# A change to a kernel

A Trainium2 kernel in Tile for eight cores. Each change is traced through the code before it is run; then its result is given, and at the end why.

## The inputs

From the reference program:

~~~python
kernel_name = 'mk_perceiver_d1_seqx_r4_db39cf'
~~~

The reference program's inputs, by name, type and shape, before any split over the cores:

~~~text
x: bfloat16 [1, 256, 1024]
ctx_4096: bfloat16 [1, 4096, 1024]
L0_xattn_Wq: bfloat16 [1024, 4096]
L0_xattn_Wk: bfloat16 [1024, 512]
L0_xattn_Wv: bfloat16 [1024, 512]
L0_xattn_Wo: bfloat16 [4096, 1024]
L0_attn_qkv_w: bfloat16 [12288, 1024]
L0_attn_out_w: bfloat16 [1024, 4096]
L0_attn_gate_w: bfloat16 [4096, 1024]
L0_attn_norm_w: bfloat16 [4096]
L0_ffn_A: bfloat16 [4, 16, 1024]
L0_ffn_B: bfloat16 [4, 1024, 16]
L0_ffn_Wr: bfloat16 [4, 1024]
~~~

## The kernel

This version passes the check below.

~~~python
import math
import numpy as np
import ml_dtypes
import concourse.bass as bass
from concourse import mybir
BF = mybir.dt.bfloat16
F32 = mybir.dt.float32
ACT = mybir.ActivationFunctionType
ALU = mybir.AluOpType
CORES = ("core_a", "core_b", "hbm")
def input_shard_spec():
    return {
        "ctx_4096": (None, CORES, None),
        "L0_xattn_Wq": (None, CORES),
        "L0_xattn_Wo": (CORES, None),
        "L0_attn_qkv_w": (CORES, None),
        "L0_attn_out_w": (None, CORES),
        "L0_attn_gate_w": (CORES, None),
        "L0_attn_norm_w": (CORES,),
    }
def _decay_table():
    H = 32
    base = 1.0 / 2.0 ** (8.0 / H)
    factor = 1.0 - 1 / (32 - 1 + 1e-05) + 1e-05
    slope = base ** (np.arange(H) + 1.0) * factor
    f = np.concatenate([np.arange(256), np.arange(128)])
    diff = f[None, :] - np.arange(128)[:, None]
    d = np.where(diff >= 0, np.exp(-slope[:, None, None] * np.maximum(diff, 0)), 0.0)
    d = d.reshape(8, 4, 128, 384).transpose(0, 2, 1, 3).reshape(8, 128, 4 * 384)
    return np.ascontiguousarray(d).astype(ml_dtypes.bfloat16)
def kernel(tc, ins, outs):
    nc = tc.nc
    x = ins["x"][0]
    ctx = ins["ctx_4096"][0]
    Wq, Wk, Wv, Wo = (ins["L0_xattn_" + n] for n in ("Wq", "Wk", "Wv", "Wo"))
    qkv_w, out_w, gate_w, norm_w = (ins["L0_attn_" + n] for n in ("qkv_w", "out_w", "gate_w", "norm_w"))
    A, B, Wr = (ins["L0_ffn_" + n] for n in ("A", "B", "Wr"))
    out = outs[0][0]
    cbf = np.zeros((128, 256), np.float32)
    cbf[:, :128] = np.eye(128)
    cbf[:, 128:] = 1.0
    cst_bf = nc.inline_tensor(cbf.astype(ml_dtypes.bfloat16), name="cst_bf")
    a = np.arange(128)
    cst_m = nc.inline_tensor(((a[:, None] % 32 == a[None, :] % 32) * 0.25).astype(np.float32), name="cst_m")
    cst_d = nc.inline_tensor(_decay_table(), name="cst_d")
    from contextlib import ExitStack
    with ExitStack() as es:
        E = es.enter_context
        pool = E(tc.sbuf_pool(name="main", bufs=1))
        pp = E(tc.sbuf_pool(name="pt", bufs=6))
        sm = E(tc.sbuf_pool(name="small", bufs=1))
        phase = ExitStack()
        bank = [phase.enter_context(tc.psum_pool(name="pa", bufs=8))]
        def T(name, shape, dt=BF, p=None, tag=None):
            return (p or pool).tile(shape, dt, name=name, tag=tag or name)
        def PT():
            return bank[0].tile([128, 1024], BF, name="t", tag="t")
        def PF():
            return bank[0].tile([128, 512], F32, name="t", tag="t")
        E(tc.manual_schedule(engines={mybir.EngineType.PE, mybir.EngineType.Activation, mybir.EngineType.DVE}))
        pid = nc.gpsimd.partition_id()
        cb = T("cb", [128, 256])
        xs = T("xs", [128, 2, 1024], tag="xs")
        cx = T("cx", [128, 4, 1024])
        wk = T("wk", [128, 8, 512])
        wv = T("wv", [128, 8, 512])
        wkg = T("wkg", [128, 8, 128])
        wvg = T("wvg", [128, 8, 128])
        wq = T("wq", [128, 8, 512])
        wo = T("wo", [128, 4, 1024])
        nat = T("nat", [128, 16, 1024])
        ow = T("ow", [128, 8, 512])
        nw = T("nw", [128, 4])
        dt_ = T("dt", [128, 4, 384])
        mm = T("mm", [128, 128], F32)
        aw = T("aw", [68, 1024])
        bnat = T("bnat", [128, 8, 64])
        xown = T("xown", [128, 256])
        cr = ctx.rearrange("(p k) c -> p k c", k=4)
        wkr = Wk.rearrange("(k p) n -> p k n", p=128)
        wvr = Wv.rearrange("(k p) n -> p k n", p=128)
        nc.sync.dma_start(out=cx[:, 0, :], in_=cr[:, 0, :])
        nc.scalar.dma_start(out=cb[:], in_=cst_bf[:, :])
        nc.sync.dma_start(out=cx[:, 1, :], in_=cr[:, 1, :])
        nc.scalar.dma_start(out=cx[:, 2, :], in_=cr[:, 2, :])
        nc.sync.dma_start(out=cx[:, 3, :], in_=cr[:, 3, :])
        nc.scalar.dma_start(out=wk[:, 0:4, :], in_=wkr[:, 0:4, :])
        nc.sync.dma_start(out=wk[:, 4:8, :], in_=wkr[:, 4:8, :])
        nc.sync.dma_start(out=xs[:], in_=x.rearrange("(p t) c -> p t c", t=2))
        for i in range(2):
            nc.sync.dma_start(out=wv[:, 4 * i : 4 * i + 4, :], in_=wvr[:, 4 * i : 4 * i + 4, :])
        nc.sync.dma_start(out=wq[:], in_=Wq.rearrange("(k p) n -> p k n", p=128))
        warm = sm.tile([128, 1], F32, name="warm")
        nc.gpsimd.memset(warm[:], 0.0)
        nc.scalar.activation(out=warm[:], in_=warm[:], func=ACT.Exp)
        g = pid // 2
        gs = nc.gpsimd.snap(g * 128)
        nc.gpsimd.tensor_copy(out=wkg[:], in_=wk[:, :, bass.ds(gs, 128)])
        nc.gpsimd.tensor_copy(out=wvg[:], in_=wv[:, :, bass.ds(gs, 128)])
        def late_loads(after):
            pid_sp = nc.sync.partition_id()
            SYNC = mybir.DependencyInfo(mybir.DependencyClass.Sync, mybir.DependencyReason.DATA)
            def late(eng, o, i):
                d = eng.dma_start(out=o, in_=i)
                tc.add_manual_dep(d.ins, after.ins.name, SYNC, reason="bulk loads behind the K/V exchange")
            qr = qkv_w.rearrange("(b p) c -> p b c", p=128)
            late(nc.sync, wo[:], Wo.rearrange("(h p) n -> p h n", p=128))
            for i in range(3):
                late(nc.sync, nat[:, 4 * i : 4 * i + 4, :], qr[:, 4 * i : 4 * i + 4, :])
            late(nc.sync, nat[:, 12:16, :], gate_w.rearrange("(b p) c -> p b c", p=128))
            late(nc.sync, ow[:], out_w.rearrange("(k p) n -> p k n", p=128))
            late(nc.sync, aw[0:64, :], A.rearrange("e r c -> (e r) c"))
            late(nc.sync, aw[64:68, :], Wr[:, :])
            late(nc.sync, mm[:], cst_m[:, :])
            for e in range(4):
                late(nc.sync, bnat[:, :, e * 16 : e * 16 + 16], B[e].rearrange("(k p) r -> p k r", p=128))
            with nc.allow_non_contiguous_dma(reason="512 gains"):
                late(nc.sync, nw[:], norm_w.rearrange("(h p) -> p h", p=128))
            late(nc.sync, dt_[:].rearrange("p h f -> p (h f)"), cst_d[bass.ds(pid_sp, 1), :, :].rearrange("o p f -> p (o f)"))
            xo = x[bass.ds(pid_sp * 32, 32), :].rearrange("(p t) (q n) -> q t p n", t=2, q=4)
            for q in range(4):
                for t in range(2):
                    late(nc.sync, xown[q * 32 + t * 16 : q * 32 + t * 16 + 16, :], xo[q, t])
        ident = cb[:, 0:128]
        ones = cb[:, 128:256]
        mhalf = T("mhalf", [128, 1], F32, sm)
        nc.gpsimd.memset(mhalf[:], -0.5)
        kb = T("kb", [128, 8, 512])
        vb = T("vb", [128, 8, 4, 128])
        kr = T("kr", [128, 8, 512])
        vr = T("vr", [128, 8, 512])
        y1 = T("y1", [128, 4, 2, 256], tag="y")
        y1r = T("y1r", [128, 8, 256])
        ho = T("ho", [128, 8, 32])
        hT = T("hT", [128, 8, 256])
        y2 = T("y2", [128, 4, 2, 256], tag="y")
        y2r = T("y2r", [128, 8, 256])
        ss = T("ss", [128, 8], F32)
        ssr = T("ssr", [128, 8], F32)
        ex = T("ex", [128, 2, 68], F32)
        exr = T("exr", [32, 8, 68], F32)
        fo = T("fo", [128, 256])
        far = T("far", [128, 8, 256])
        cc = E(
            tc.collective(
                replica_groups=[list(range(8))],
                shared_outs=[kr[:], vr[:], y1r[:], hT[:], y2r[:], ssr[:], exr[:], far[:]],
                sems=10,
            )
        )
        def xchg(k, dst, src, **kw):
            inc = cc.remote_dma_broadcast_einops(dst, src, remote_sem=cc.sems[k], **kw)
            cc.wait_inc(cc.sems[k], inc, acquire=[dst])
        def ln_rows(src, dst, n):
            st = sm.tile([128, 2, 6], F32, name="st%d" % n)
            mv = sm.tile([128, 2], F32, name="mv%d" % n)
            rs = sm.tile([128, 1], F32, name="rs%d" % n)
            for h in range(2):
                nc.vector.bn_stats(out=st[:, h, :], in_=src[:, h * 512 : h * 512 + 512])
            nc.vector.bn_aggr(out=mv[:], in_=st[:].rearrange("p a b -> p (a b)"))
            nc.vector.tensor_scalar(out=rs[:], in0=mv[:, 1:2], scalar1=1e-5, scalar2=None, op0=ALU.add)
            nc.gpsimd.tensor_tensor(out=rs[:], in0=rs[:], in1=mhalf[:], op=ALU.pow)
            nc.vector.tensor_scalar(out=dst, in0=src, scalar1=mv[:, 0:1], scalar2=rs[:], op0=ALU.subtract, op1=ALU.mult)
        xn = T("xn", [128, 2, 1024], tag="xn")
        xT = T("xT", [128, 8, 2, 128], tag="xT")
        cT = T("cT", [128, 8, 4, 128], tag="cT")
        for k in range(4):
            tp = PT()
            for j in range(8):
                nc.tensor.transpose(tp[:, j * 128 : j * 128 + 128], cx[:, k, j * 128 : j * 128 + 128], ident)
            (nc.scalar.copy if k % 2 else nc.vector.tensor_copy)(out=cT[:, :, k, :], in_=tp[:].rearrange("p (j n) -> p j n", j=8))
        ks = [PF() for _ in range(4)]
        def k_mm(gi, j):
            nc.tensor.matmul(ks[gi][:], lhsT=wk[:, j, gi * 128 : gi * 128 + 128], rhs=cT[:, j].rearrange("p k n -> p (k n)"), start=j == 0, stop=j == 7)
        for j in range(4):
            for gi in range(4):
                k_mm(gi, j)
        for gi in range(4):
            for j in range(4, 8):
                k_mm(gi, j)
            nc.vector.tensor_copy(out=kb[:, 2 * gi, :], in_=ks[gi][:])
            nc.scalar.copy(out=kb[:, 2 * gi + 1, :], in_=ks[gi][:])
        xchg(0, kr[:], kb[:], rearrange="R p S f -> S p R f")
        for t in range(2):
            ln_rows(xs[:, t, :], xn[:, t, :], t)
        vb2 = vb[:].rearrange("p (g u) k d -> p g u k d", u=2)
        def v_rows(k):
            f = PF()
            for j in range(8):
                nc.tensor.matmul(f[:], lhsT=cT[:, j, k, :], rhs=wv[:, j, :], start=j == 0, stop=j == 7)
            fv = f[:].rearrange("p (g d) -> p g d", g=4)
            nc.vector.tensor_copy(out=vb2[:, :, 0, k, :], in_=fv)
            nc.scalar.copy(out=vb2[:, :, 1, k, :], in_=fv)
        for k in range(3):
            v_rows(k)
        for t in range(2):
            tp = PT()
            for j in range(8):
                nc.tensor.transpose(tp[:, j * 128 : j * 128 + 128], xn[:, t, j * 128 : j * 128 + 128], ident)
            (nc.scalar.copy if t % 2 else nc.vector.tensor_copy)(out=xT[:, :, t, :], in_=tp[:].rearrange("p (j n) -> p j n", j=8))
        v_rows(3)
        xchg(1, vr[:], vb[:].rearrange("p s k d -> p s (k d)"), rearrange="R p S f -> S p R f")
        late_loads(cc.last_trigger)
        qT = T("qT", [128, 1024])
        for u in range(2):
            f = PF()
            for h in range(2):
                for j in range(8):
                    nc.tensor.matmul(f[:, h * 256 : h * 256 + 256], lhsT=wq[:, j, (2 * u + h) * 128 : (2 * u + h) * 128 + 128], rhs=xT[:, j].rearrange("p t n -> p (t n)"), start=j == 0, stop=j == 7)
            (nc.scalar.copy, nc.vector.tensor_copy)[u](out=qT[:, u * 512 : u * 512 + 512], in_=f[:])
        kl = T("kl", [128, 256])
        vl = T("vl", [128, 256])
        f = PF()
        for j in range(8):
            nc.tensor.matmul(f[:, 0:256], lhsT=wkg[:, j, :], rhs=xT[:, j].rearrange("p t n -> p (t n)"), start=j == 0, stop=j == 7)
        nc.vector.tensor_copy(out=kl[:], in_=f[:, 0:256])
        f = PF()
        for t in range(2):
            for j in range(8):
                nc.tensor.matmul(f[:, t * 128 : t * 128 + 128], lhsT=xT[:, j, t, :], rhs=wvg[:, j, :], start=j == 0, stop=j == 7)
        nc.vector.tensor_copy(out=vl[:], in_=f[:, 0:256])
        ktiles = [(kl, kl[:, t * 128 : t * 128 + 128], vl[:, t * 128 : t * 128 + 128]) for t in range(2)]
        for k in range(4):
            for r in range(8):
                ktiles.append((kr, kr[:, r, k * 128 : k * 128 + 128], vr[:, r, k * 128 : k * 128 + 128]))
        NK = len(ktiles)
        scale = 1.0 / math.sqrt(128.0)
        phase.close()
        phase = ExitStack()
        po = E(tc.psum_pool(name="po", bufs=1, side="right", reuse_waits="tile"))
        ps = phase.enter_context(tc.psum_pool(name="ps", bufs=3, reuse_waits="tile"))
        o = [po.tile([128, 512], F32, name="o%d" % u) for u in range(2)]
        pts = []
        acc = T("acc", [128, 2, 1024])
        def scores(j):
            s = ps.tile([128, 1024], F32, name="s", tag="s")
            for u in range(2):
                nc.tensor.matmul(s[:, u * 512 : u * 512 + 512], lhsT=ktiles[j][1], rhs=qT[:, u * 512 : u * 512 + 512], start=True, stop=True)
            p = pp.tile([128, 1024], BF, name="p", tag="p")
            nc.scalar.activation(out=p[:], in_=s[:], func=ACT.Exp, scale=scale)
            pts.append(p)
            if j < 32:
                gi, r = divmod(j, 8)
                if r == 1:
                    nc.vector.tensor_add(out=acc[:, min(gi, 1), :], in0=pts[j - 1][:], in1=p[:])
                elif r > 1:
                    nc.vector.tensor_add(out=acc[:, min(gi, 1), :], in0=acc[:, min(gi, 1), :], in1=p[:])
                    if r == 7 and 0 < gi < 3:
                        nc.vector.tensor_add(out=acc[:, 0, :], in0=acc[:, 0, :], in1=acc[:, min(gi, 1), :])
        def av(j):
            for u in range(2):
                nc.tensor.matmul(o[u][:], lhsT=ktiles[j][2], rhs=pts[j][:, u * 512 : u * 512 + 512], start=j == 0, stop=j == NK - 1)
        wT = {k: T("wT_" + k, [128, 4, 1024], tag=t) for k, t in (("q", "cx"), ("k", "cT"), ("v", "wk"), ("g", "wv"))}
        KIND = [("qkv"[b % 3], b // 3) for b in range(12)] + [("g", h) for h in range(4)]
        owT = T("owT", [128, 4, 1024], tag="vb")
        ORDER = [2, 5, 8, 11, 0, 1, 12, 3, 4, 13, 6, 7, 14, 9, 10, 15, 16, 17, 18, 19]
        def wt_block(b, cp):
            tp = PT()
            if b < 16:
                for j in range(8):
                    nc.tensor.transpose(tp[:, j * 128 : j * 128 + 128], nat[:, b, j * 128 : j * 128 + 128], ident)
                dst = wT[KIND[b][0]][:, KIND[b][1], :]
            else:
                for j in range(8):
                    nc.tensor.transpose(tp[:, j * 128 : j * 128 + 128], ow[:, j, (b - 16) * 128 : (b - 16) * 128 + 128], ident)
                dst = owT[:, b - 16, :]
            cp(out=dst, in_=tp[:])
        CP = (nc.vector.tensor_copy, nc.scalar.copy)
        oT = T("oT", [128, 4, 2, 128])
        oS = T("oS", [128, 1024])
        rl = sm.tile([128, 8], F32, name="rl")
        rb = sm.tile([128, 8], BF, name="rb")
        scores(0)
        scores(1)
        for j in range(2, NK):
            scores(j)
            av(j - 2)
        phase.close()
        phase = E(ExitStack())
        bank[0] = phase.enter_context(tc.psum_pool(name="pc", bufs=6, reuse_waits="tile"))
        l = PF()
        av(NK - 2)
        for n, src in enumerate((acc[:, 0, :], acc[:, 1, :], pts[32][:], pts[33][:])):
            for c in range(8):
                nc.tensor.matmul(l[:, n * 8 + c : n * 8 + c + 1], lhsT=src[:, c * 128 : c * 128 + 128], rhs=ones[:, 0:1], start=True, stop=True)
        av(NK - 1)
        nc.vector.tensor_reduce(out=rl[:], in_=l[:, 0:32].rearrange("p (n c) -> p c n", n=4), axis=mybir.AxisListType.X, op=ALU.add)
        with nc.allow_low_precision("weights in bf16"):
            nc.vector.reciprocal(out=rb[:], in_=rl[:])
        for u in range(2):
            nc.scalar.copy(out=oS[:, u * 512 : u * 512 + 512], in_=o[u][:])
        nblk = 0
        for u in range(2):
            R = PF()
            for c in range(4):
                nc.tensor.matmul(R[:, c * 128 : c * 128 + 128], lhsT=rb[:, 4 * u + c : 4 * u + c + 1].to_broadcast([128, 128]), rhs=ident, start=True, stop=True)
            nc.vector.tensor_mul(out=oT[:].rearrange("p h t n -> p (h t n)")[:, u * 512 : u * 512 + 512], in0=R[:], in1=oS[:, u * 512 : u * 512 + 512])
        for _ in range(2):
            wt_block(ORDER[nblk], CP[1])
            nblk += 1
        def project_and_send(lhs, w, y, yr, k):
            for u in range(2):
                for t in range(2):
                    s = PF()
                    for h in range(4):
                        nc.tensor.matmul(s[:], lhsT=lhs(h, t), rhs=w[:, h, u * 512 : u * 512 + 512], start=h == 0, stop=h == 3)
                    CP[t](out=y[:, 2 * u : 2 * u + 2, t, :], in_=s[:].rearrange("p (q n) -> p q n", q=2))
                xchg(k + u, yr[64 * u : 64 * u + 64], y[:, 2 * u : 2 * u + 2].rearrange("p q t n -> p (q t) n"), rearrange="R (S p) j n -> S (j p) R n")
        project_and_send(lambda h, t: oT[:, h, t, :], wo, y1, y1r, 2)
        for n in range(4):
            wt_block(ORDER[nblk], CP[n % 2])
            nblk += 1
        epsr = sm.tile([128, 3], F32, name="epsr")
        nc.gpsimd.memset(epsr[:], 0.0)
        nc.gpsimd.memset(epsr[:, 1:2], 1e-5)
        def row_stats(src, n):
            st = sm.tile([128, 6], F32, name="bst%d" % n)
            mv = sm.tile([128, 3], F32, name="bmv%d" % n)
            va = sm.tile([128, 1], F32, name="bva%d" % n)
            rs = sm.tile([128, 1], F32, name="brs%d" % n)
            f = PF()
            nc.tensor.matmul(f[:, 0:3], lhsT=mm[:], rhs=epsr[:], start=True, stop=False)
            nc.vector.bn_stats(out=st[:], in_=src)
            nc.vector.bn_aggr(out=mv[:, 0:2], in_=st[:])
            nc.vector.scalar_tensor_tensor(out=mv[:, 1:2], in0=mv[:, 0:1], scalar=mv[:, 0:1], in1=mv[:, 1:2], op0=ALU.mult, op1=ALU.add)
            nc.vector.tensor_scalar(out=mv[:, 2:3], in0=mv[:, 0:1], scalar1=-1.0, scalar2=None, op0=ALU.mult)
            nc.tensor.matmul(f[:, 0:3], lhsT=mm[:], rhs=mv[:], start=False, stop=True)
            nc.vector.tensor_scalar(out=va[:], in0=f[:, 0:1], scalar1=f[:, 2:3], scalar2=f[:, 1:2], op0=ALU.mult, op1=ALU.add)
            nc.gpsimd.tensor_tensor(out=rs[:], in0=va[:], in1=mhalf[:], op=ALU.pow)
            return f[:, 0:1], va, rs
        def sum_sources(yr, extra):
            f = PF()
            for r in range(8):
                nc.tensor.matmul(f[:, 0:256], lhsT=ident, rhs=yr[:, r, :], start=r == 0, stop=r == 7 and extra is None)
            if extra is not None:
                nc.tensor.matmul(f[:, 0:256], lhsT=ident, rhs=extra, start=False, stop=True)
            return f
        f = sum_sources(y1r, xown[:])
        x1 = T("x1", [128, 256], F32)
        nc.vector.tensor_copy(out=x1[:], in_=f[:, 0:256])
        me1, va1, rs1 = row_stats(x1[:], 1)
        h1 = T("h1", [128, 256])
        for n in range(3):
            wt_block(ORDER[nblk], nc.scalar.copy)
            nblk += 1
        nc.vector.tensor_scalar(out=h1[:], in0=x1[:], scalar1=me1, scalar2=rs1[:], op0=ALU.subtract, op1=ALU.mult)
        tp = PT()
        for b in range(2):
            nc.tensor.transpose(tp[:, b * 128 : b * 128 + 128], h1[:, b * 128 : b * 128 + 128], ident)
        for b in range(2):
            CP[0](
                out=ho[:].rearrange("c (q b) (p t) -> c b q t p", b=2, t=2)[:, b],
                in_=tp[:, b * 128 : b * 128 + 128].rearrange("c (q t p) -> c q t p", q=4, t=2),
            )
        xchg(4, hT[:], ho[:].rearrange("c k i -> c (k i)"), repeat="R p f -> S p R f")
        hv = hT[:].rearrange("c r (k i) -> c r k i", k=8)
        n = 0
        while nblk < 14:
            wt_block(ORDER[nblk], CP[n % 2])
            nblk += 1
            n += 1
        awm = sm.tile([68, 1], F32, name="awm")
        nc.vector.tensor_reduce(out=awm[:], in_=aw[:], axis=mybir.AxisListType.X, op=ALU.add)
        nc.vector.tensor_scalar(out=awm[:], in0=awm[:], scalar1=1.0 / 1024, scalar2=None, op0=ALU.mult)
        awc = T("awc", [68, 1024])
        nc.vector.tensor_scalar(out=awc[:], in0=aw[:], scalar1=awm[:], scalar2=None, op0=ALU.subtract)
        awT = T("awT", [128, 8, 68])
        tp = PT()
        for j in range(8):
            nc.tensor.transpose(tp[:, j * 68 : j * 68 + 68], awc[:, j * 128 : j * 128 + 128], ident[0:68, 0:68])
        nc.vector.tensor_copy(out=awT[:].rearrange("p j n -> p (j n)"), in_=tp[:, 0 : 8 * 68])
        bT = T("bT", [64, 8, 128])
        tp = PT()
        for j in range(8):
            nc.tensor.transpose(tp[0:64, j * 128 : j * 128 + 128], bnat[:, j, :], ident)
        nc.scalar.mul(out=bT[:].rearrange("p j n -> p (j n)"), in_=tp[0:64, :], mul=4.0)
        w2 = T("w2", [128, 4, 68])
        f = PF()
        for h in range(4):
            for j in range(8):
                nc.tensor.matmul(f[:, h * 68 : h * 68 + 68], lhsT=ow[:, j, h * 128 : h * 128 + 128], rhs=awT[:, j, :], start=j == 0, stop=j == 7)
        nc.vector.tensor_copy(out=w2[:].rearrange("p h n -> p (h n)"), in_=f[:, 0 : 4 * 68])
        hx = T("hx", [128, 8, 32])
        nc.gpsimd.tensor_copy(out=hx[:].rearrange("c k (t p) -> c k t p", t=2), in_=ho[:].rearrange("c k (p t) -> c k t p", t=2))
        f = PF()
        for j in range(8):
            nc.tensor.matmul(f[0:32, 0:68], lhsT=hx[:, j, :], rhs=awT[:, j, :], start=j == 0, stop=j == 7)
        sd1 = sm.tile([32, 1], F32, name="sd1")
        nc.vector.tensor_mul(out=sd1[:], in0=va1[0:32, :], in1=rs1[0:32, :])
        xa = T("xa", [32, 68], F32)
        nc.vector.tensor_scalar(out=xa[:], in0=f[0:32, 0:68], scalar1=sd1[:], scalar2=None, op0=ALU.mult)
        hc = T("hc", [128, 8, 256], tag="xn")
        nc.vector.tensor_copy(out=hc[:, 0:4, :].rearrange("c k (r i) -> c k r i", r=8), in_=hv[:, :, 0:4, :].rearrange("c r k i -> c k r i"))
        nc.gpsimd.tensor_copy(out=hc[:, 4:8, :].rearrange("c k (r i) -> c k r i", r=8), in_=hv[:, :, 4:8, :].rearrange("c r k i -> c k r i"))
        vs = T("vs", [128, 2, 512], tag="wkg")
        wv3 = wT["v"][:].rearrange("c b (k n) -> c b k n", k=8)
        def v_proj():
            for nt in range(2):
                f = PF()
                for j in range(8):
                    nc.tensor.matmul(f[:], lhsT=hc[:, j, nt * 128 : nt * 128 + 128], rhs=wv3[:, :, j, :], start=j == 0, stop=j == 7)
                nc.scalar.activation(out=vs[:, nt, :], in_=f[:], func=ACT.Silu)
        gt = T("gt", [128, 4, 256])
        GT = T("GT", [128, 4, 256], tag="wvg")
        nwh = sm.tile([128, 4], F32, name="nwh")
        nc.vector.tensor_scalar(out=nwh[:], in0=nw[:], scalar1=0.5, scalar2=None, op0=ALU.mult)
        sq = T("sq", [128, 4, 256], tag="oS")
        qk = T("qk", [128, 4, 2, 256], tag="xT")
        sT = T("sT", [128, 4, 384], tag="acc")
        def proj(b, dst):
            kind, hh = KIND[b]
            for j in range(8):
                nc.tensor.matmul(dst, lhsT=wT[kind][:, hh, j * 128 : j * 128 + 128], rhs=hv[:, :, j, :], start=j == 0, stop=j == 7)
        for h in range(4):
            s = PF()
            proj(3 * h, s[:, 0:256])
            proj(3 * h + 1, s[:, 256:512])
            nc.scalar.activation(out=qk[:, h].rearrange("p a n -> p (a n)"), in_=s[:], func=ACT.Silu)
            if h == 0:
                v_proj()
            s = PF()
            proj(12 + h, s[:, 0:256])
            nc.scalar.activation(out=gt[:, h, :], in_=s[:, 0:256], func=ACT.Tanh, scale=0.5)
            nc.vector.tensor_scalar(out=gt[:, h, :], in0=gt[:, h, :], scalar1=1.0, scalar2=nwh[:, h : h + 1], op0=ALU.add, op1=ALU.mult)
            for n in range(2 if nblk < 20 else 0):
                wt_block(ORDER[nblk], CP[0])
                nblk += 1
            f = PF()
            nc.tensor.matmul(f[:, 0:256], lhsT=qk[:, h, 1, 0:128], rhs=qk[:, h, 0, :], start=True, stop=True)
            nc.tensor.matmul(f[:, 256:384], lhsT=qk[:, h, 1, 128:256], rhs=qk[:, h, 0, 128:256], start=True, stop=True)
            nc.vector.tensor_mul(out=sT[:, h, :], in0=f[:, 0:384], in1=dt_[:, h, :])
            f = PF()
            nc.tensor.matmul(f[:, 0:256], lhsT=vs[:, 0, h * 128 : h * 128 + 128], rhs=sT[:, h, 0:256], start=True, stop=False)
            nc.tensor.matmul(f[:, 128:256], lhsT=vs[:, 1, h * 128 : h * 128 + 128], rhs=sT[:, h, 256:384], start=False, stop=True)
            nc.scalar.activation(out=sq[:, h, :], in_=f[:, 0:256], func=ACT.Square)
            nc.vector.tensor_mul(out=GT[:, h, :], in0=f[:, 0:256], in1=gt[:, h, :])
        f = PF()
        for t in range(2):
            for h in range(4):
                nc.tensor.matmul(f[:, t : t + 1], lhsT=sq[:, h, t::2], rhs=ones[:, 0:1], start=h == 0, stop=h == 3)
        for q in range(4):
            nc.vector.tensor_copy(out=ss[:, 2 * q : 2 * q + 2], in_=f[:, 0:2])
        xchg(5, ssr[:], ss[:], rearrange="R (S p) j -> S (j p) R")
        f = PF()
        for t in range(2):
            for h in range(4):
                nc.tensor.matmul(f[:, t * 68 : t * 68 + 68], lhsT=GT[:, h, t::2], rhs=w2[:, h, :], start=h == 0, stop=h == 3)
        nc.vector.tensor_copy(out=ex[:].rearrange("p t n -> p (t n)"), in_=f[:, 0:136])
        xchg(6, exr[:], ex[:], rearrange="R (S p) t n -> S (t p) R n")
        project_and_send(lambda h, t: GT[:, h, t::2], owT, y2, y2r, 7)
        rv = sm.tile([128, 1], F32, name="rv")
        nc.vector.tensor_reduce(out=rv[:], in_=ssr[:], axis=mybir.AxisListType.X, op=ALU.add)
        nc.vector.tensor_scalar(out=rv[:], in0=rv[:], scalar1=1.0 / 4096, scalar2=1e-5, op0=ALU.mult, op1=ALU.add)
        nc.gpsimd.tensor_tensor(out=rv[:], in0=rv[:], in1=mhalf[:], op=ALU.pow)
        ya = sm.tile([32, 68], F32, name="ya")
        nc.vector.tensor_reduce(out=ya[:], in_=exr[:].rearrange("p r n -> p n r"), axis=mybir.AxisListType.X, op=ALU.add)
        z = sm.tile([32, 72], F32, name="z")
        nc.gpsimd.memset(z[:, 68:72], -3.0e38)
        nc.vector.scalar_tensor_tensor(out=z[:, 0:68], in0=ya[:], scalar=rv[0:32, :], in1=xa[:], op0=ALU.mult, op1=ALU.add)
        top = sm.tile([32, 8], F32, name="top")
        nc.vector.max(out=top[:], in_=z[:, 64:72])
        mid = sm.tile([32, 1], F32, name="mid")
        nc.vector.tensor_scalar(out=mid[:], in0=top[:, 0:1], scalar1=top[:, 1:2], scalar2=0.5, op0=ALU.add, op1=ALU.mult)
        gd = sm.tile([32, 4], F32, name="gd")
        nc.vector.tensor_scalar(out=gd[:], in0=z[:, 64:68], scalar1=mid[:], scalar2=None, op0=ALU.subtract)
        mk = sm.tile([32, 4], F32, name="mk")
        nc.vector.tensor_scalar(out=mk[:], in0=z[:, 64:68], scalar1=top[:, 1:2], scalar2=0.5, op0=ALU.is_ge, op1=ALU.mult)
        mq = sm.tile([32, 64], F32, name="mq")
        nc.vector.tensor_mul(out=mq[:].rearrange("p (e r) -> p e r", e=4), in0=z[:, 0:64].rearrange("p (e r) -> p e r", e=4), in1=mk[:].unsqueeze(2).to_broadcast([32, 4, 16]))
        f = sum_sources(y2r, None)
        x2 = T("x2", [128, 256], F32)
        nc.vector.scalar_tensor_tensor(out=x2[:], in0=f[:, 0:256], scalar=rv[:], in1=x1[:], op0=ALU.mult, op1=ALU.add)
        me2, va2, rs2 = row_stats(x2[:], 2)
        nc.scalar.activation(out=gd[:], in_=gd[:], func=ACT.Tanh, scale=rs2[0:32, :])
        ge = sm.tile([32, 4], F32, name="ge")
        nc.vector.tensor_scalar(out=ge[:], in0=gd[:], scalar1=1.0, scalar2=rs2[0:32, :], op0=ALU.add, op1=ALU.mult)
        gm = sm.tile([32, 64], BF, name="gm")
        nc.vector.tensor_mul(out=gm[:].rearrange("p (e r) -> p e r", e=4), in0=mq[:].rearrange("p (e r) -> p e r", e=4), in1=ge[:].unsqueeze(2).to_broadcast([32, 4, 16]))
        tp = PT()
        nc.tensor.transpose(tp[0:64, 0:32], gm[:], ident[0:32, 0:32])
        gmT = sm.tile([64, 32], BF, name="gmT")
        nc.vector.tensor_copy(out=gmT[:], in_=tp[0:64, 0:32])
        f = PF()
        for q in range(4):
            nc.tensor.matmul(f[q * 32 : q * 32 + 32, 0:256], lhsT=gmT[:], rhs=bT[:].rearrange("p j n -> p (j n)")[:, q * 256 : q * 256 + 256], start=True, stop=True, tile_position=(0, q * 32))
        nc.vector.tensor_add(out=fo[:], in0=f[:, 0:256], in1=x2[:])
        xchg(9, far[:], fo[:], repeat="R (j p) n -> S (R p) j n", sizes={"p": 16})
        fv = far[:].rearrange("p (q t) n -> p t q n", t=2)
        ov = out.rearrange("(p t) (q n) -> p t q n", t=2, q=4)
        nc.sync.dma_start(out=ov[:, 0], in_=fv[:, 0])
        nc.scalar.dma_start(out=ov[:, 1], in_=fv[:, 1])
~~~

## The check

Each version is built for the chip and then run in the instruction-level simulator with its race detector on. The run must end, and the outputs must be finite and agree with the reference within bounds. A version can fail by a data race, a semaphore race, a deadlock, NaN or inf, wrong values, a read of memory that it has not written, or a refusal by the build. The simulator fills memory that was never written with NaN and refuses most reads of bytes that still belong to an earlier tile. Tile gives a tile its slot at its first write; tiles of one tag take their slots in the order in which the code first writes them, while other ready work may be reordered; a deadlock over slots is found when the kernel is built.

## Change 1, to the kernel above

~~~diff
--- before.py
+++ after.py
@@ -91,7 +91,12 @@
             nc.sync.dma_start(out=wv[:, 4 * i : 4 * i + 4, :], in_=wvr[:, 4 * i : 4 * i + 4, :])
         nc.sync.dma_start(out=wq[:], in_=Wq.rearrange("(k p) n -> p k n", p=128))
         warm = sm.tile([128, 1], F32, name="warm")
-        nc.gpsimd.memset(warm[:], 0.0)
+        nc.vector.memset(warm[:], 0.0)
+        wz = T("wz", [128, 512], tag="oS")
+        nc.vector.memset(wz[:], 0.0)
+        f = PF()
+        for _ in range(6):
+            nc.tensor.matmul(f[:], lhsT=wz[:, 0:128], rhs=wz[:], start=True, stop=True)
         nc.scalar.activation(out=warm[:], in_=warm[:], func=ACT.Exp)
         g = pid // 2
         gs = nc.gpsimd.snap(g * 128)
@@ -145,7 +150,7 @@
             tc.collective(
                 replica_groups=[list(range(8))],
                 shared_outs=[kr[:], vr[:], y1r[:], hT[:], y2r[:], ssr[:], exr[:], far[:]],
-                sems=10,
+                sems=11,
             )
         )
         def xchg(k, dst, src, **kw):
@@ -253,7 +258,7 @@
         wT = {k: T("wT_" + k, [128, 4, 1024], tag=t) for k, t in (("q", "cx"), ("k", "cT"), ("v", "wk"), ("g", "wv"))}
         KIND = [("qkv"[b % 3], b // 3) for b in range(12)] + [("g", h) for h in range(4)]
         owT = T("owT", [128, 4, 1024], tag="vb")
-        ORDER = [2, 5, 8, 11, 0, 1, 12, 3, 4, 13, 6, 7, 14, 9, 10, 15, 16, 17, 18, 19]
+        ORDER = [2, 5, 8, 11, 0, 1, 3, 4, 12, 6, 7, 13, 9, 10, 14, 15, 16, 17, 18, 19]
         def wt_block(b, cp):
             tp = PT()
             if b < 16:
@@ -270,50 +275,68 @@
         oS = T("oS", [128, 1024])
         rl = sm.tile([128, 8], F32, name="rl")
         rb = sm.tile([128, 8], BF, name="rb")
+        awm = sm.tile([68, 1], F32, name="awm")
+        awc = T("awc", [68, 1024])
+        nblk = 0
+        def blocks(n, cps):
+            nonlocal nblk
+            for i in range(n):
+                wt_block(ORDER[nblk], cps[i % len(cps)])
+                nblk += 1
         scores(0)
         scores(1)
         for j in range(2, NK):
             scores(j)
             av(j - 2)
-        phase.close()
-        phase = E(ExitStack())
-        bank[0] = phase.enter_context(tc.psum_pool(name="pc", bufs=6, reuse_waits="tile"))
-        l = PF()
-        av(NK - 2)
-        for n, src in enumerate((acc[:, 0, :], acc[:, 1, :], pts[32][:], pts[33][:])):
+            if j == 27:
+                nc.vector.tensor_reduce(out=awm[:], in_=aw[:], axis=mybir.AxisListType.X, op=ALU.add)
+                nc.vector.tensor_scalar(out=awm[:], in0=awm[:], scalar1=1.0 / 1024, scalar2=None, op0=ALU.mult)
+                nc.vector.tensor_scalar(out=awc[:], in0=aw[:], scalar1=awm[:], scalar2=None, op0=ALU.subtract)
+        l = ps.tile([128, 1024], F32, name="s", tag="s")
+        def row_sums(n, src):
             for c in range(8):
                 nc.tensor.matmul(l[:, n * 8 + c : n * 8 + c + 1], lhsT=src[:, c * 128 : c * 128 + 128], rhs=ones[:, 0:1], start=True, stop=True)
+        row_sums(0, acc[:, 0, :])
+        row_sums(1, acc[:, 1, :])
+        row_sums(2, pts[32][:])
+        av(NK - 2)
+        row_sums(3, pts[33][:])
         av(NK - 1)
         nc.vector.tensor_reduce(out=rl[:], in_=l[:, 0:32].rearrange("p (n c) -> p c n", n=4), axis=mybir.AxisListType.X, op=ALU.add)
         with nc.allow_low_precision("weights in bf16"):
             nc.vector.reciprocal(out=rb[:], in_=rl[:])
-        for u in range(2):
-            nc.scalar.copy(out=oS[:, u * 512 : u * 512 + 512], in_=o[u][:])
-        nblk = 0
-        for u in range(2):
+        nc.scalar.copy(out=oS[:, 0:512], in_=o[0][:])
+        nc.vector.tensor_copy(out=oS[:, 512:1024], in_=o[1][:])
+        phase.close()
+        phase = E(ExitStack())
+        bank[0] = phase.enter_context(tc.psum_pool(name="pc", bufs=6, reuse_waits="tile"))
+        for t in range(2):
             R = PF()
-            for c in range(4):
-                nc.tensor.matmul(R[:, c * 128 : c * 128 + 128], lhsT=rb[:, 4 * u + c : 4 * u + c + 1].to_broadcast([128, 128]), rhs=ident, start=True, stop=True)
-            nc.vector.tensor_mul(out=oT[:].rearrange("p h t n -> p (h t n)")[:, u * 512 : u * 512 + 512], in0=R[:], in1=oS[:, u * 512 : u * 512 + 512])
-        for _ in range(2):
-            wt_block(ORDER[nblk], CP[1])
-            nblk += 1
-        def project_and_send(lhs, w, y, yr, k):
+            for h in range(4):
+                nc.tensor.matmul(R[:, h * 128 : h * 128 + 128], lhsT=rb[:, 2 * h + t : 2 * h + t + 1].to_broadcast([128, 128]), rhs=ident, start=True, stop=True)
+            nc.vector.tensor_mul(out=oT[:, :, t, :], in0=R[:].rearrange("p (h n) -> p h n", h=4), in1=oS[:].rearrange("p (h t n) -> p h t n", h=4, t=2)[:, :, t, :])
+        blocks(1, CP[1:])
+        def project_and_send(lhs, w, y, yr, k, between=None):
             for u in range(2):
                 for t in range(2):
                     s = PF()
                     for h in range(4):
                         nc.tensor.matmul(s[:], lhsT=lhs(h, t), rhs=w[:, h, u * 512 : u * 512 + 512], start=h == 0, stop=h == 3)
                     CP[t](out=y[:, 2 * u : 2 * u + 2, t, :], in_=s[:].rearrange("p (q n) -> p q n", q=2))
+                    if between is not None and u == 0 and t == 1:
+                        between()
                 xchg(k + u, yr[64 * u : 64 * u + 64], y[:, 2 * u : 2 * u + 2].rearrange("p q t n -> p (q t) n"), rearrange="R (S p) j n -> S (j p) R n")
         project_and_send(lambda h, t: oT[:, h, t, :], wo, y1, y1r, 2)
-        for n in range(4):
-            wt_block(ORDER[nblk], CP[n % 2])
-            nblk += 1
+        awT = T("awT", [128, 8, 68])
+        tp = PT()
+        for j in range(8):
+            nc.tensor.transpose(tp[:, j * 68 : j * 68 + 68], awc[:, j * 128 : j * 128 + 128], ident[0:68, 0:68])
+        nc.vector.tensor_copy(out=awT[:].rearrange("p j n -> p (j n)"), in_=tp[:, 0 : 8 * 68])
+        blocks(3, CP[::-1])
         epsr = sm.tile([128, 3], F32, name="epsr")
         nc.gpsimd.memset(epsr[:], 0.0)
         nc.gpsimd.memset(epsr[:, 1:2], 1e-5)
-        def row_stats(src, n):
+        def row_stats(src, n, fill=(0, 0)):
             st = sm.tile([128, 6], F32, name="bst%d" % n)
             mv = sm.tile([128, 3], F32, name="bmv%d" % n)
             va = sm.tile([128, 1], F32, name="bva%d" % n)
@@ -324,9 +347,11 @@
             nc.vector.bn_aggr(out=mv[:, 0:2], in_=st[:])
             nc.vector.scalar_tensor_tensor(out=mv[:, 1:2], in0=mv[:, 0:1], scalar=mv[:, 0:1], in1=mv[:, 1:2], op0=ALU.mult, op1=ALU.add)
             nc.vector.tensor_scalar(out=mv[:, 2:3], in0=mv[:, 0:1], scalar1=-1.0, scalar2=None, op0=ALU.mult)
+            blocks(fill[0], CP[1:])
             nc.tensor.matmul(f[:, 0:3], lhsT=mm[:], rhs=mv[:], start=False, stop=True)
             nc.vector.tensor_scalar(out=va[:], in0=f[:, 0:1], scalar1=f[:, 2:3], scalar2=f[:, 1:2], op0=ALU.mult, op1=ALU.add)
             nc.gpsimd.tensor_tensor(out=rs[:], in0=va[:], in1=mhalf[:], op=ALU.pow)
+            blocks(fill[1], CP)
             return f[:, 0:1], va, rs
         def sum_sources(yr, extra):
             f = PF()
@@ -337,12 +362,9 @@
             return f
         f = sum_sources(y1r, xown[:])
         x1 = T("x1", [128, 256], F32)
-        nc.vector.tensor_copy(out=x1[:], in_=f[:, 0:256])
-        me1, va1, rs1 = row_stats(x1[:], 1)
+        nc.scalar.copy(out=x1[:], in_=f[:, 0:256])
+        me1, va1, rs1 = row_stats(f[:, 0:256], 1, fill=(2, 2))
         h1 = T("h1", [128, 256])
-        for n in range(3):
-            wt_block(ORDER[nblk], nc.scalar.copy)
-            nblk += 1
         nc.vector.tensor_scalar(out=h1[:], in0=x1[:], scalar1=me1, scalar2=rs1[:], op0=ALU.subtract, op1=ALU.mult)
         tp = PT()
         for b in range(2):
@@ -353,42 +375,10 @@
                 in_=tp[:, b * 128 : b * 128 + 128].rearrange("c (q t p) -> c q t p", q=4, t=2),
             )
         xchg(4, hT[:], ho[:].rearrange("c k i -> c (k i)"), repeat="R p f -> S p R f")
-        hv = hT[:].rearrange("c r (k i) -> c r k i", k=8)
-        n = 0
-        while nblk < 14:
-            wt_block(ORDER[nblk], CP[n % 2])
-            nblk += 1
-            n += 1
-        awm = sm.tile([68, 1], F32, name="awm")
-        nc.vector.tensor_reduce(out=awm[:], in_=aw[:], axis=mybir.AxisListType.X, op=ALU.add)
-        nc.vector.tensor_scalar(out=awm[:], in0=awm[:], scalar1=1.0 / 1024, scalar2=None, op0=ALU.mult)
-        awc = T("awc", [68, 1024])
-        nc.vector.tensor_scalar(out=awc[:], in0=aw[:], scalar1=awm[:], scalar2=None, op0=ALU.subtract)
-        awT = T("awT", [128, 8, 68])
-        tp = PT()
-        for j in range(8):
-            nc.tensor.transpose(tp[:, j * 68 : j * 68 + 68], awc[:, j * 128 : j * 128 + 128], ident[0:68, 0:68])
-        nc.vector.tensor_copy(out=awT[:].rearrange("p j n -> p (j n)"), in_=tp[:, 0 : 8 * 68])
-        bT = T("bT", [64, 8, 128])
-        tp = PT()
-        for j in range(8):
-            nc.tensor.transpose(tp[0:64, j * 128 : j * 128 + 128], bnat[:, j, :], ident)
-        nc.scalar.mul(out=bT[:].rearrange("p j n -> p (j n)"), in_=tp[0:64, :], mul=4.0)
-        w2 = T("w2", [128, 4, 68])
-        f = PF()
-        for h in range(4):
-            for j in range(8):
-                nc.tensor.matmul(f[:, h * 68 : h * 68 + 68], lhsT=ow[:, j, h * 128 : h * 128 + 128], rhs=awT[:, j, :], start=j == 0, stop=j == 7)
-        nc.vector.tensor_copy(out=w2[:].rearrange("p h n -> p (h n)"), in_=f[:, 0 : 4 * 68])
         hx = T("hx", [128, 8, 32])
         nc.gpsimd.tensor_copy(out=hx[:].rearrange("c k (t p) -> c k t p", t=2), in_=ho[:].rearrange("c k (p t) -> c k t p", t=2))
-        f = PF()
-        for j in range(8):
-            nc.tensor.matmul(f[0:32, 0:68], lhsT=hx[:, j, :], rhs=awT[:, j, :], start=j == 0, stop=j == 7)
-        sd1 = sm.tile([32, 1], F32, name="sd1")
-        nc.vector.tensor_mul(out=sd1[:], in0=va1[0:32, :], in1=rs1[0:32, :])
-        xa = T("xa", [32, 68], F32)
-        nc.vector.tensor_scalar(out=xa[:], in0=f[0:32, 0:68], scalar1=sd1[:], scalar2=None, op0=ALU.mult)
+        hv = hT[:].rearrange("c r (k i) -> c r k i", k=8)
+        blocks(6, CP[::-1])
         hc = T("hc", [128, 8, 256], tag="xn")
         nc.vector.tensor_copy(out=hc[:, 0:4, :].rearrange("c k (r i) -> c k r i", r=8), in_=hv[:, :, 0:4, :].rearrange("c r k i -> c k r i"))
         nc.gpsimd.tensor_copy(out=hc[:, 4:8, :].rearrange("c k (r i) -> c k r i", r=8), in_=hv[:, :, 4:8, :].rearrange("c r k i -> c k r i"))
@@ -411,47 +401,76 @@
             kind, hh = KIND[b]
             for j in range(8):
                 nc.tensor.matmul(dst, lhsT=wT[kind][:, hh, j * 128 : j * 128 + 128], rhs=hv[:, :, j, :], start=j == 0, stop=j == 7)
-        for h in range(4):
+        def qk_proj(h):
             s = PF()
             proj(3 * h, s[:, 0:256])
             proj(3 * h + 1, s[:, 256:512])
             nc.scalar.activation(out=qk[:, h].rearrange("p a n -> p (a n)"), in_=s[:], func=ACT.Silu)
-            if h == 0:
-                v_proj()
+        def gate(h):
             s = PF()
             proj(12 + h, s[:, 0:256])
             nc.scalar.activation(out=gt[:, h, :], in_=s[:, 0:256], func=ACT.Tanh, scale=0.5)
             nc.vector.tensor_scalar(out=gt[:, h, :], in0=gt[:, h, :], scalar1=1.0, scalar2=nwh[:, h : h + 1], op0=ALU.add, op1=ALU.mult)
-            for n in range(2 if nblk < 20 else 0):
-                wt_block(ORDER[nblk], CP[0])
-                nblk += 1
+        def decayed(h):
             f = PF()
             nc.tensor.matmul(f[:, 0:256], lhsT=qk[:, h, 1, 0:128], rhs=qk[:, h, 0, :], start=True, stop=True)
             nc.tensor.matmul(f[:, 256:384], lhsT=qk[:, h, 1, 128:256], rhs=qk[:, h, 0, 128:256], start=True, stop=True)
             nc.vector.tensor_mul(out=sT[:, h, :], in0=f[:, 0:384], in1=dt_[:, h, :])
+        def mix(h):
             f = PF()
             nc.tensor.matmul(f[:, 0:256], lhsT=vs[:, 0, h * 128 : h * 128 + 128], rhs=sT[:, h, 0:256], start=True, stop=False)
             nc.tensor.matmul(f[:, 128:256], lhsT=vs[:, 1, h * 128 : h * 128 + 128], rhs=sT[:, h, 256:384], start=False, stop=True)
             nc.scalar.activation(out=sq[:, h, :], in_=f[:, 0:256], func=ACT.Square)
             nc.vector.tensor_mul(out=GT[:, h, :], in0=f[:, 0:256], in1=gt[:, h, :])
-        f = PF()
-        for t in range(2):
-            for h in range(4):
-                nc.tensor.matmul(f[:, t : t + 1], lhsT=sq[:, h, t::2], rhs=ones[:, 0:1], start=h == 0, stop=h == 3)
-        for q in range(4):
-            nc.vector.tensor_copy(out=ss[:, 2 * q : 2 * q + 2], in_=f[:, 0:2])
-        xchg(5, ssr[:], ss[:], rearrange="R (S p) j -> S (j p) R")
+        qk_proj(0)
+        v_proj()
+        for h in range(4):
+            decayed(h)
+            if h < 3:
+                qk_proj(h + 1)
+            gate(h)
+            blocks((1, 1, 2, 2)[h], CP[:1])
+            mix(h)
+        def send_ss():
+            f = PF()
+            for t in range(2):
+                for h in range(4):
+                    nc.tensor.matmul(f[:, t : t + 1], lhsT=sq[:, h, t::2], rhs=ones[:, 0:1], start=h == 0, stop=h == 3)
+            nc.vector.tensor_copy(out=ss[:].rearrange("p (q t) -> p q t", q=4), in_=f[:, 0:2].unsqueeze(1).to_broadcast([128, 4, 2]))
+            xchg(5, ssr[:], ss[:], rearrange="R (S p) j -> S (j p) R")
+        project_and_send(lambda h, t: GT[:, h, t::2], owT, y2, y2r, 7, send_ss)
+        w2 = T("w2", [128, 4, 68])
+        f = PF()
+        for h in range(4):
+            for j in range(8):
+                nc.tensor.matmul(f[:, h * 68 : h * 68 + 68], lhsT=ow[:, j, h * 128 : h * 128 + 128], rhs=awT[:, j, :], start=j == 0, stop=j == 7)
+        nc.vector.tensor_copy(out=w2[:].rearrange("p h n -> p (h n)"), in_=f[:, 0 : 4 * 68])
         f = PF()
         for t in range(2):
             for h in range(4):
                 nc.tensor.matmul(f[:, t * 68 : t * 68 + 68], lhsT=GT[:, h, t::2], rhs=w2[:, h, :], start=h == 0, stop=h == 3)
         nc.vector.tensor_copy(out=ex[:].rearrange("p t n -> p (t n)"), in_=f[:, 0:136])
         xchg(6, exr[:], ex[:], rearrange="R (S p) t n -> S (t p) R n")
-        project_and_send(lambda h, t: GT[:, h, t::2], owT, y2, y2r, 7)
+        f = PF()
+        for j in range(8):
+            nc.tensor.matmul(f[0:32, 0:68], lhsT=hx[:, j, :], rhs=awT[:, j, :], start=j == 0, stop=j == 7)
+        sd1 = sm.tile([32, 1], F32, name="sd1")
+        nc.vector.tensor_mul(out=sd1[:], in0=va1[0:32, :], in1=rs1[0:32, :])
+        xa = T("xa", [32, 68], F32)
+        nc.vector.tensor_scalar(out=xa[:], in0=f[0:32, 0:68], scalar1=sd1[:], scalar2=None, op0=ALU.mult)
         rv = sm.tile([128, 1], F32, name="rv")
         nc.vector.tensor_reduce(out=rv[:], in_=ssr[:], axis=mybir.AxisListType.X, op=ALU.add)
         nc.vector.tensor_scalar(out=rv[:], in0=rv[:], scalar1=1.0 / 4096, scalar2=1e-5, op0=ALU.mult, op1=ALU.add)
         nc.gpsimd.tensor_tensor(out=rv[:], in0=rv[:], in1=mhalf[:], op=ALU.pow)
+        bT = T("bT", [64, 8, 128])
+        f = sum_sources(y2r, None)
+        x2 = T("x2", [128, 256], F32)
+        nc.vector.scalar_tensor_tensor(out=x2[:], in0=f[:, 0:256], scalar=rv[:], in1=x1[:], op0=ALU.mult, op1=ALU.add)
+        me2, va2, rs2 = row_stats(x2[:], 2)
+        tp = PT()
+        for j in range(8):
+            nc.tensor.transpose(tp[0:64, j * 128 : j * 128 + 128], bnat[:, j, :], ident)
+        nc.scalar.mul(out=bT[:].rearrange("p j n -> p (j n)"), in_=tp[0:64, :], mul=4.0)
         ya = sm.tile([32, 68], F32, name="ya")
         nc.vector.tensor_reduce(out=ya[:], in_=exr[:].rearrange("p r n -> p n r"), axis=mybir.AxisListType.X, op=ALU.add)
         z = sm.tile([32, 72], F32, name="z")
@@ -467,10 +486,6 @@
         nc.vector.tensor_scalar(out=mk[:], in0=z[:, 64:68], scalar1=top[:, 1:2], scalar2=0.5, op0=ALU.is_ge, op1=ALU.mult)
         mq = sm.tile([32, 64], F32, name="mq")
         nc.vector.tensor_mul(out=mq[:].rearrange("p (e r) -> p e r", e=4), in0=z[:, 0:64].rearrange("p (e r) -> p e r", e=4), in1=mk[:].unsqueeze(2).to_broadcast([32, 4, 16]))
-        f = sum_sources(y2r, None)
-        x2 = T("x2", [128, 256], F32)
-        nc.vector.scalar_tensor_tensor(out=x2[:], in0=f[:, 0:256], scalar=rv[:], in1=x1[:], op0=ALU.mult, op1=ALU.add)
-        me2, va2, rs2 = row_stats(x2[:], 2)
         nc.scalar.activation(out=gd[:], in_=gd[:], func=ACT.Tanh, scale=rs2[0:32, :])
         ge = sm.tile([32, 4], F32, name="ge")
         nc.vector.tensor_scalar(out=ge[:], in0=gd[:], scalar1=1.0, scalar2=rs2[0:32, :], op0=ALU.add, op1=ALU.mult)
@@ -484,8 +499,10 @@
         for q in range(4):
             nc.tensor.matmul(f[q * 32 : q * 32 + 32, 0:256], lhsT=gmT[:], rhs=bT[:].rearrange("p j n -> p (j n)")[:, q * 256 : q * 256 + 256], start=True, stop=True, tile_position=(0, q * 32))
         nc.vector.tensor_add(out=fo[:], in0=f[:, 0:256], in1=x2[:])
-        xchg(9, far[:], fo[:], repeat="R (j p) n -> S (R p) j n", sizes={"p": 16})
-        fv = far[:].rearrange("p (q t) n -> p t q n", t=2)
+        for u in range(2):
+            xchg(9 + u, far[:, 4 * u : 4 * u + 4], fo[64 * u : 64 * u + 64], repeat="R (j p) n -> S (R p) j n", sizes={"p": 16})
         ov = out.rearrange("(p t) (q n) -> p t q n", t=2, q=4)
-        nc.sync.dma_start(out=ov[:, 0], in_=fv[:, 0])
-        nc.scalar.dma_start(out=ov[:, 1], in_=fv[:, 1])
+        for u in range(2):
+            fv = far[:, 4 * u : 4 * u + 4].rearrange("p (q t) n -> p t q n", t=2)
+            for t in range(2):
+                (nc.sync, nc.scalar)[t].dma_start(out=ov[:, t, 2 * u : 2 * u + 2], in_=fv[:, t])
~~~

### Trace

1. Hunks in order.
 - Warm-up: `warm` memset moves to DVE; `wz` (tag "oS", [128,512] bf16) is zeroed; six matmuls go into one `PF()` of pool "pa".
 - `sems` 10→11.
 - `ORDER` is permuted.
 - `awm`/`awc` move to j==27; `blocks` owns `nblk`.
 - Row sums `l` move from pool "pc" to pool "ps", tag "s"; the `oS` copy is split between ACT and DVE.
 - The `R` loop runs over t instead of u.
 - `project_and_send` gains `between`; `awT` moves up.
 - `row_stats` gains `fill`; its first source becomes PSUM `f[:, 0:256]`; `x1` is copied by ACT.
 - `hx` and `hv` are reordered; the head loop is split into functions.
 - `send_ss` becomes a broadcast copy inside `project_and_send`; `w2`, `xa`, `bT` and `x2` move.
 - `far` is sent in two halves on semaphores 9 and 10, and stored by four DMAs.

2. Warm-up. `wz` is written by DVE before PE reads it. The f tile has 512 fp32 columns, 2048 bytes, one bank. Does the extra tile block the eight-slot pool? First-write order is warm f (slot 0), four transposes (1–4), then ks[0..2] (5–7) and ks[3] (slot 0). The warm tile has no reader and its last access is an earlier PE matmul, so slot 0 is free by then. The tag "oS" sequence by first write is `wz`, `oS`, `sq`. The slot is sized by the largest, 2048 bytes per partition, so space does not grow. `warm` is written by DVE before the ACT Exp. Closed.

3. `awm` at j==27. DVE runs in program order and now waits there for `aw`. Could that wait close a cycle? `aw` comes by sync DMAs that depend on `cc.last_trigger`, the trigger of exchange 1, whose source `vb` is filled before the scores. None of those loads needs a score tile or a `p` tile. While DVE waits, at most six `p` tiles fill and ACT pauses; the DMA still lands. Both `aw` pieces (rows 0–63 and 64–67) are tracked writes. No cycle.

4. `l` in "ps". There are 34 score tiles on three slots, so `l` is tile 34 and takes slot 34 mod 3 = 1, last held by tile 31, released by its Exp. PSUM use stays 2 banks for `po` plus 3×2 for `ps`. The row sums use columns 0..31 of one bank, each with `start=True`. Does each start erase earlier sums? The Trainium skill's PSUM page states that the flag clears has_written bits, not data, and each column is one complete group, so the earlier numbers remain. `acc[:, 1]` is complete after j=31, and `pts[32]`, `pts[33]` are among the last six tiles of `pp`. `o[0]` and `o[1]` are copied after `av(NK - 1)` in code order.

5. Pool change. `phase.close()` now follows the reduction of `l`. "pc" takes six banks beside the two of `po`. The first `R` tiles may wait for `l` or score tiles; their readers (`tensor_reduce`, Exp) all stand earlier in DVE and ACT order. No circular wait.

6. `R` by t. Column block c of `qT` is 2h+t, as each head has 256 columns. For t=0 the lhsT columns are 0,2,4,6; for t=1 they are 1,3,5,7. R column h*128+n is the reciprocal for (h,t,n); `oS` viewed as "(h t n)" and indexed t matches, as does `oT[:, :, t, :]`. One operand is in PSUM and one in SBUF, which VectorE allows. Values are kept.

7. Block counts. `blocks` runs 1, 3, then 2+2 in `row_stats`, then 6, then 1+1+2+2: total 20, the length of `ORDER`. After 4: 2,5,8,11 (all v). After 8: 0,1,3,4. After 14: 12,6,7,13,9,10. Then h=0 gives 14, h=1 gives 15, h=2 gives 16,17, h=3 gives 18,19.
 Readers: `qk_proj(0)` needs 0,1; `v_proj` needs the v blocks; `gate(0)` 12; `qk_proj(1)` 3,4; `gate(1)` 13; `qk_proj(2)` 6,7; `gate(2)` 14, written at h=0; `qk_proj(3)` 9,10; `gate(3)` 15, written at h=1. `owT` blocks 16–19 precede its use in `project_and_send`. Each is written first.

8. `row_stats(f[:, 0:256], 1, fill=(2, 2))`. The statistics group opens with start=True, then two transpose blocks run before its start=False matmul. Do the transposes clear its bits? The clear covers one 2 KiB bank, and `PT()` tiles are other live tiles in other banks. Slots: source f, stats f, then four blocks fill six; the `h1` transpose tile reuses the source slot, after `bn_stats` and the `x1` copy. `me1` keeps the stats slot until `h1`. That fits.
 ACT (`x1`) and DVE (`bn_stats`) both read one bank. Colliding reads are an error on the chip, but Tile orders two engines on the same bank of a tensor. `h1` and the later `x2` read `x1` after its ACT write, a tracked dependency.

9. Head loop, h=0: `decayed(0)` reads `qk[:,0]` after its Silu; `qk_proj(1)`, `gate(0)`, one block, `mix(0)` reads `vs` and `sT[:,0]`. Middle trip h=2: `decayed(2)`, `qk_proj(3)`, `gate(2)`. Last h=3: no projection, `gate(3)`, two blocks, `mix(3)`. Every PSUM tile has its reader at the same point of ACT or DVE order, so six slots recycle without a cycle. In `mix` the second matmul writes 128:256 with the bits set by the first, hence accumulates.

10. `send_ss`: `ss` viewed "(q t)" receives f[:, t] in column 2q+t, identical to the four removed copies; the read is a zero-step source. `between` fires at u=0, t=1, after `s` was copied. `f` inside is local. Trigger order becomes 5, 7, 8, 6, 9, 10, the same on all cores; each core sends 5 without needing another's 7, so no cross-core cycle appears.

11. Moved readers: `w2` reads `ow` and `awT`, both still live under their own tags; `hx` is copied from `ho` before its matmul; `va1`, `rs1` have own names in `sm`. `sum_sources(y2r, None)` follows exchanges 7 and 8, and `rv` exists before `x2`. `bT` is written before the final matmuls, `rs2` before the Tanh.

12. Final exchange. `fo[64u:64u+64]` with p=16 gives j=4, and `far[:, 4u:4u+4]` is [128,4,256]: shapes agree. Row q*32+t*16+p means j=2q+t, so u=1 carries q=2,3. `fv` gives [p,t,2,n], matching `ov[:, t, 2u:2u+2]`. Semaphores 9 and 10 each serve one exchange, within 11. Could a store read an unarrived half? Each `xchg` has `acquire=[dst]` for exactly the half read. Whether the broadcast accepts a destination sliced in its free dimension is not visible in the printed lines; partition slices of `yr` are in use.

13. Weighing: no certain fault was met. The riskiest new access is the split `far` exchange, closed by `cc.wait_inc(cc.sems[k], inc, acquire=[dst])` with separate indices 9 and 10; next is the shared PSUM read of `f` in `row_stats`, closed by bank ordering. The forecast is that the version will pass.

Verdict before the run: it passes the check (chance of passing: 83 in 100).

### Result

The version passed the check.

## Why change 1 passed

A near version read memory that it had not written, or went out of bounds:

~~~text
concourse.bass_interp.WorkerFailure: Worker process crashed during simulation: 1 (exit code 1), 2 (exit code 1), 3 (exit code 1), 4 (exit code 1), 5 (exit code 1), 6 (exit code 1), 7 (exit code 1), 8 (exit code 1)
Worker 1 raised RuntimeError: Attempt to read data for sbuf tensor wT_g_451 (id: 58) accessed memory that's potentially conflicting with
- wv_114 (line 55, id: 10)
(The other workers' errors are in this exception's `raised`, and on stderr.)
~~~

From that version to this one:

~~~diff
--- before.py
+++ after.py
@@ -429,11 +429,7 @@
             if h < 3:
                 qk_proj(h + 1)
-                gate(h)
-            else:
-                gate(h)
-                blocks(20 - nblk, CP[:1])
+            gate(h)
+            blocks((1, 1, 2, 2)[h], CP[:1])
             mix(h)
-            if h == 2:
-                blocks(2, CP[:1])
         def send_ss():
             f = PF()
~~~

The gate weights are the tight spot. `wT_g` shares tag "wv" with the projection weights, both 8192 bytes per partition, and is filled one 2048-byte head slice at a time by `wt_block`. Before the head loop 1+3+(2+2)+6 = 14 blocks run, so `ORDER` has delivered 12 and 13 but not 14 and 15, which are gate heads 2 and 3.

`blocks((1, 1, 2, 2)[h], CP[:1])` delivers 14 at h=0 and 15 at h=1. `gate(2)` and `gate(3)` therefore read written slices.

The near version transposed nothing at h=0 and h=1. It called `gate(2)` at h=2 and only after `mix(2)` ran `blocks(2, CP[:1])`, so the matmuls of `gate(2)` took `wT["g"]` slice 2 while those bytes still held `wv`. That fits the message's pair, `wT_g_451` against `wv_114`; the message does not name the head, but by the printed lines `gate(2)` is the only `wT["g"]` read that stands before its fill: block 15 was written at h=2, before `gate(3)`.

The deciding rule comes from the check and the message: most reads of bytes that still belong to an earlier tile are refused, the read of `wT_g` among them. Tracking orders a read behind writes already issued, not behind a write that stands later in the code. A chip run of either version is not run.

The trace in hindsight. The forecast was right. Step 7 decided it: it listed the 20 blocks and put "`gate(2)` 14, written at h=0" and "`gate(3)` 15, written at h=1", and the near version broke the first of these two orders. Recounted, 1+3+4+6+6 = 20 and the delivery order agree with `ORDER`. Step 12 left open whether the broadcast accepts a destination sliced in its free dimension; the pass settles that the build and simulator accept `far[:, 4 * u : 4 * u + 4]`. Step 13 ranked that exchange riskiest, where the near run failed at the block order.

To carry over. When the fills of a sliced tile are spread over loop trips, count per trip which slice each call writes and check that it stands before the call that reads it, above all where the tile's tag still holds an earlier tile's bytes.
